# A change to a kernel

A Trainium2 kernel in raw Bass. Each change is traced through the code before it is run; then its result is given, and at the end why.

## The inputs

From the reference program:

~~~python
kernel_name = 'mk_conv_preact_d4_conv_nchw64_r2_4673d9'
~~~

The reference program's inputs, by name, type and shape:

~~~text
x: float32 [8, 32, 128, 128]
L0_conv_conv_w: float32 [32, 32, 3, 3]
L0_conv_conv_b: float32 [32]
L0_conv_bn_gamma: float32 [32]
L0_conv_bn_beta: float32 [32]
L0_conv_filt_x: float32 [1, 1, 3, 3]
L0_conv_filt_y: float32 [1, 1, 3, 3]
L1_conv_weight: float32 [32, 32, 3, 3]
L1_conv_bias: float32 [32]
L1_conv_op_w: float32 [81, 9]
L1_conv_op_b: float32 [81]
L2_conv_gate_w: float32 [1]
L2_conv_gate_b: float32 [1]
L3_conv_w1r: float32 [32, 32, 16, 16]
L3_conv_w1i: float32 [32, 32, 16, 16]
L3_conv_w2r: float32 [32, 32, 16, 16]
L3_conv_w2i: float32 [32, 32, 16, 16]
L3_conv_conv_w: float32 [32, 32, 3, 3]
L3_conv_conv_b: float32 [32]
~~~

## The kernel

This version passes the check below. Parts that the changes do not touch are left out, as marked.

~~~python
from contextlib import ExitStack
import concourse.bass as bass
from concourse import mybir
F32 = mybir.dt.float32
BF16 = mybir.dt.bfloat16
ALU = mybir.AluOpType
ACT = mybir.ActivationFunctionType
AX = mybir.AxisListType
B, C, H, W = 8, 32, 128, 128
P = 128
G = P // C
RB = H // G
PW = W + 2
PLANE = (H + 2) * PW
TAIL = 8
CR = 4
CHUNKS = RB // CR
SPAN = CR * PW
NPX = CR * W
TAPS = 9
STACKS = 3
COMBOS = 21
ITEMS = 2 * COMBOS
MODES = 16
KX = 2 * MODES
BIAS_ROWS = 3
PAIRS = [(0, 0), (1, 0), (2, 0), (0, 1), (1, 1), (0, 2)]
KROWS = BIAS_ROWS + TAPS * len(PAIRS)
GN_EPS = BN_EPS = 1e-5
MAG_EPS = 1e-6
TRING = 6
START = 1
NORM_SLOTS = ((14, 70), (143, 157))
EVAC_CREDIT = 1
TANH_CREDIT = 1
MIX_CREDIT = 2
SLOTS = CHUNKS * COMBOS
BATCH_ITEMS = 2 * SLOTS
LEAD = 2
QC = C // 4
CSPAN = (CR + 2) * PW
YPW = W + 4
CONST = {}
# ... lines 44 to 48 left out
NCONST = _at
def pool_item(i):
    if any(first <= i // 2 < last for first, last in NORM_SLOTS):
        return i % 2 == 1
    return i % 10 in (1, 4, 7)
# ... lines 54 to 58 left out
def stack_of(s):
    return s // 9 if s < 18 else 2
class Ticks:
    def __init__(self, eng, sem, base=0):
        self.eng, self.sem, self.base, self.n = eng, sem, base, 0
    def inc(self, ins):
        ins.then_inc(self.sem, 1)
        self.n += 1
        return ins
    def wait(self):
        self.eng.wait_ge(self.sem, START + self.base + self.n)
def four_layers(nc, x, conv0_w, conv0_b, bn_gamma, bn_beta, filt_x, filt_y, conv1_w, mix1_w, conv1_b, op_rows,
                gate_w, gate_b, w1r, w1i, w2r, w2i, conv3_w, conv3_b, consts, out):
    def dram(name, shape, dt=F32):
        return nc.dram_tensor(name, shape, dt, kind="Internal")
    PADDED = C * PLANE + TAIL
# ... lines 75 to 78 left out
    rows_dram = dram("rows_dram", (B, KROWS - BIAS_ROWS, H * PW), BF16)
# ... lines 80 to 85 left out
    def image_rows(t, b):
        flat = t.ap()[bass.ds(b, 1), 0:C * PLANE].rearrange("a (c h w) -> (a h) c w", c=C, w=PW)
        return flat
    def window(t, b, channels, first, n):
        planes = bass.AP(tensor=t, offset=0, ap=[[PADDED, B], [PLANE, channels], [RB * PW, G], [1, (RB - CR + 2) * PW + 2 + SPAN]])
        return planes[bass.ds(b, 1), :, :, bass.ds(first, n)].rearrange("a c g n -> (a c) g n")
    with ExitStack() as ctx:
        def sb(name, shape, dt=F32):
            return ctx.enter_context(nc.sbuf_tensor(name, shape, dt))
        def once(name):
            return ctx.enter_context(nc.semaphore(name))
        counted = []
        def sem(name):
            counted.append(once(name))
            return counted[-1]
        xh = sb("xh", [P, C, W])
        xn = sb("xn", [P, C, PW])
        tmp = sb("tmp", [P, C, W])
        ypb = sb("ypb", [P, C * YPW])
        stack = sb("stack", [P, 2, STACKS, G, SPAN])
        cstack = sb("cstack", [3 * C, G, CSPAN])
        norms = sb("norms", [P, 2, G, SPAN], BF16)
        ring = sb("ring", [P, TRING, 2 * NPX])
        lo = sb("lo", [P, 2, NPX])
        lo3 = sb("lo3", [P, NPX])
        sq = sb("sq", [P, NPX])
        k = sb("k", [P, NCONST])
        circ = sb("circ", [P, 8, P])
        opw = sb("opw", [P, COMBOS, P], BF16)
# ... lines 115 to 144 left out
        ps = ctx.enter_context(nc.psum_tensor("ps", [P, 8, NPX], F32))
        SUM, SIDE = 4, 6
        yp = ypb[:, :].rearrange("p (c w) -> p c w", c=C)
        z = ypb[:, 0:C * 2 * KX].rearrange("p (c r x) -> p c r x", c=C, r=2)
        stackf = stack[:, :, :, :, :].rearrange("p a s g n -> p (a s g n)")
        ringf = ring[:, :, :].rearrange("p a n -> p (a n)")
        stack0 = [stackf[0:3 * C, G * CSPAN * n:G * CSPAN * (n + 1)].rearrange("p (g n) -> p g n", g=G) for n in range(4)]
        op_in = stackf[0:KROWS, 0:COMBOS * P]
        shift = ringf[:, 4096:4096 + 5 * P].rearrange("p (a n) -> p a n", a=5)
        bst = ringf[:, 5120:5120 + B * CHUNKS * 6].rearrange("p (n s) -> p n s", s=6)
        op_rest = ringf[0:KROWS, 0:COMBOS * P]
        wm = stackf[:, 0:4 * C * 64].rearrange("p (r t o m) -> p r t o m", r=2, t=2, o=C)
        ys = ringf[:, 0:2048].rearrange("p (a b m) -> p a b m", a=8, b=B)
        v2 = stackf[0:KX, 0:C * B * 2 * MODES].rearrange("p (o b m) -> p o b m", o=C, b=B)
        v2b = xn[0:KX, :, :].rearrange("p c w -> p (c w)")[:, 0:C * 2 * MODES].rearrange("p (o m) -> p o m", o=C)
        u = ringf[:, 2048:4096].rearrange("p (m n) -> p m n", m=C // 2)
        xh2 = ypb[:, 0:C * W].rearrange("p (c w) -> p c w", c=C)
        tmp2 = stackf[:, C * B * 2 * MODES:C * B * 2 * MODES + C * W].rearrange("p (c w) -> p c w", c=C)
        def const(name, rows=P):
            a, b = CONST[name]
            return k[0:rows, a:b]
# ... lines 166 to 170 left out
            def __init__(self, name):
                self.stats, self.mean, self.dev, self.var, self.shifted, self.root, self.out = (
                    sem(f"{name}_{s}") for s in ("stats", "mean", "dev", "var", "shifted", "root", "out"))
        gn0, gn1, gn2, gn3 = Norm("gn0"), Norm("gn1"), Norm("gn2"), Norm("gn3")
        const_loaded, par_loaded, zero_ready, init_done, op_ready, filt_ready = (once(n) for n in (
            "const_loaded", "par_loaded", "zero_ready", "init_done", "op_ready", "filt_ready"))
        border_done = sem("border_done")
        step0, head_step, tail_step = sem("step0"), sem("head_step"), sem("tail_step")
        x_loaded, xn0_stored, conv0_mm, conv0_evac, conv0_stat = (sem(n) for n in ("x_loaded", "xn0_stored", "conv0_mm", "conv0_evac", "conv0_stat"))
        stack0_loaded = [sem(f"stack0_loaded{n}") for n in range(4)]
        y_stored = [sem("y_stored0"), sem("y_stored1")]
        bn_dev, bn_mat, bn_var, bn_sd, bn_ready = (once(n) for n in ("bn_dev", "bn_mat", "bn_var", "bn_sd", "bn_ready"))
        xh_loaded, y_loaded, bn_applied, relu_done, c5_mm, c3_mm, c3_sq, c5_used, c3_used = (sem(n) for n in (
# ... lines 184 to 187 left out
        stack_loaded, norms_loaded = [sem("stack_loaded0"), sem("stack_loaded1")], [sem("norms_loaded0"), sem("norms_loaded1")]
        spread_mm, tanh_done, prod_dve, prod_pool, mix_mm, sum_evac = (sem(n) for n in (
            "spread_mm", "tanh_done", "prod_dve", "prod_pool", "mix_mm", "sum_evac"))
# ... lines 191 to 200 left out
        out_stored = [sem("out_stored0"), sem("out_stored1")]
        def settle(eng):
            eng.nop(nofuse=True)
        block = ctx.enter_context(nc.Block())
        PARS = 14
        BORDERS = (2 * (2 * 2 + 1) + 4) * B
        HALF = CHUNKS // 2
        pool_items = sum(pool_item(n) for n in range(BATCH_ITEMS))
        dve_items = BATCH_ITEMS - pool_items
        LOAD_STACK = 16 * 4 * STACKS
        LOAD_CONV = 16 * 3
        X2_SLOT, NORM2_SLOT, GRAY_SLOT, ATT_SLOT = 14, 18, 31, 42
        NORM3_SLOT, DFT_SLOT = 50, 62
        BN_SLOT, RELU_SLOT, FILT_SLOT, FILT_STEP = 64, 71, 75, 8
        NORM1_SLOT, CHAN_SLOT = 141, 151
        NEXT_SLOT = 158
        @block.sync
        def _(sp):
            def rows_in(tile, image, loaded):
                rows = image.rearrange("a c h w -> (a h) c w")
                for h0 in (0, H // 2):
                    sp.dma_start(tile[h0:h0 + H // 2, :, :], rows[h0:h0 + H // 2]).then_inc(loaded, 16)
            def at(t, b):
                return t[bass.ds(b, 1)]
            def conv_window(dst, src, b, chunk, loaded):
                for dx in range(3):
                    sp.dma_start(dst[C * dx:C * dx + C, :, :], window(src, b, C, chunk * CR * PW + dx, CSPAN)).then_inc(loaded, 16)
            def layer1_chunk(b, chunk):
                par = chunk % 2
                for j in range(4 * STACKS):
                    s, q = divmod(j, 4)
                    dy, dx = divmod(min(j, 8), 3)
                    sp.dma_start(stack[C * q:C * q + C, par, s, :, :],
                                 window(pad1, b, C, (chunk * CR + dy) * PW + dx, SPAN)).then_inc(stack_loaded[par], 16)
                rows = rows_dram.ap()[bass.ds(b, 1)].rearrange("a k (g n) -> (a k) g n", g=G)
                sp.dma_start(norms[BIAS_ROWS:KROWS, par, :, :], rows[:, :, chunk * SPAN:chunk * SPAN + SPAN]).then_inc(norms_loaded[par], 16)
            sp.dma_start(k[:, :], consts[:, 0:NCONST]).then_inc(const_loaded, 16)
            sp.dma_start(ringf[:, 4096:4096 + 5 * P], consts[:, NCONST:NCONST + 5 * P]).then_inc(const_loaded, 16)
            for dst, src in ((op_in, op_rows), (w_mix[:, :, :], mix1_w), (w_conv[:, 0, :, :], conv0_w), (w_conv1[:, :, :], conv1_w),
                             (w_conv[:, 1, :, :], conv3_w), (bias[:, 0:1], conv0_b), (bias[:, 1:2], conv1_b), (bias[:, 2:3], conv3_b),
                             (gam[:, 0:C], bn_gamma.partition_broadcast(P)), (gam[:, C:2 * C], bn_beta.partition_broadcast(P)),
                             (fil[:, 0:TAPS], filt_x.partition_broadcast(P)), (fil[:, TAPS:], filt_y.partition_broadcast(P)),
# ... lines 243 to 246 left out
            for b in range(B):
# ... lines 248 to 252 left out
                                 rp[0:3, 0, :]).then_inc(border_done, 16)
                for pad in (pad0, pad1, pad3):
                    sp.dma_start(pad.ap()[b:b + 1, C * PLANE:PADDED], tmp[0:1, 0, 0:TAIL]).then_inc(border_done, 16)
                sp.dma_start(parts_dram.ap()[b:b + 1, 3 * PLANE:], rp[0:1, 0, 0:TAIL]).then_inc(border_done, 16)
            sp.wait_ge(border_done, START + 16 * BORDERS)
            sp.wait_ge(op_ready, 1)
            def store_padded0(b):
                sp.wait_ge(gn0.out, START + b + 1)
                sp.dma_start(image_rows(pad0, b)[1:H + 1], xn[:, :, :]).then_inc(xn0_stored, 16)
            def pass1(b, last):
                sp.wait_ge(xn0_stored, START + 16 * (b + 1))
                settle(sp)
                for chunk in range(CHUNKS):
# ... lines 266 to 278 left out
            for par in range(2):
                sp.wait_ge(y_stored[par], START + 16 * B * HALF)
            def load_y(h):
                rows_in(tmp, at(y_dram, h), y_loaded)
            def load_x(h):
                rows_in(xh, at(x, h), xh_loaded)
            def store_x1(h):
                sp.wait_ge(gn1.stats, START + h + 1)
                sp.dma_start(x1_dram[bass.ds(h, 1)].rearrange("a c h w -> (a h) c w"), xh[:, :, :]).then_inc(x1_stored, 16)
            def store_xn1(h):
                sp.wait_ge(gn1.out, START + h + 1)
                sp.dma_start(image_rows(pad1, h)[1:H + 1], xn[:, :, :]).then_inc(xn1_stored, 16)
            def store_norms(h):
                sp.wait_ge(norm_split, START + h + 1)
                own = parts_dram.ap()[bass.ds(h, 1), 0:3 * PLANE].rearrange("a (c h w) -> (a h) c w", c=3, w=PW)
                sp.dma_start(own[1:H + 1], rp[:, :, :]).then_inc(parts_stored, 16)
            def spread_norms(h):
# ... lines 296 to 298 left out
                for n, (_, part) in enumerate(PAIRS):
                    for dy in range(3):
                        r0 = TAPS * n + 3 * dy
                        first = part * PLANE + dy * PW
                        sp.dma_start(rows_dram.ap()[bass.ds(h, 1), r0:r0 + 3].rearrange("a k n -> (a k) n"),
                                     shifted[bass.ds(h, 1), :, first:first + H * PW].rearrange("a k n -> (a k) n")).then_inc(rows_stored, 16)
            def first_chunk(h):
                sp.wait_ge(xn1_stored, START + 16 * (h + 1))
# ... lines 307 to 317 left out
            def store_x3(t):
                sp.wait_ge(x3_done, START + 4 * (t + 1))
                sp.dma_start(x3_dram[bass.ds(t, 1)].rearrange("a c h w -> (a h) c w"), xh[:, :, :]).then_inc(x3_stored, 16)
# ... lines 321 to 339 left out
            def tail_steps(t, c, heads):
                if c == 5:
                    tail_loads(t, heads)
                if c == NORM3_SLOT:
                    store_x3(t)
                if c == DFT_SLOT:
                    store_xn3(t)
                if c >= FILT_SLOT - 5 and (c - FILT_SLOT + 5) % FILT_STEP == 0 and (c - FILT_SLOT + 5) // FILT_STEP < CHUNKS:
                    conv3_chunk(t, (c - FILT_SLOT + 5) // FILT_STEP)
            def head_steps(h, c):
                if c == NORM3_SLOT + 1:
                    sp.wait_ge(x3_done, START + 4 * (h - 1))
                    sp.wait_ge(x1_stored, START + 16 * h)
                    settle(sp)
                    load_y(h)
                if c == DFT_SLOT + 1:
                    sp.wait_ge(x3_stored, START + 16 * (h - 1))
                    sp.wait_ge(gn3.out, START + h - 1)
                    settle(sp)
                    load_x(h)
                if c == NORM1_SLOT + 1:
                    store_x1(h)
                if c == CHAN_SLOT - 1:
                    store_xn1(h)
                if c == CHAN_SLOT + 4:
                    store_norms(h)
                    spread_norms(h)
                if c == NEXT_SLOT:
                    sp.wait_ge(mix_mm, START + MIX_CREDIT + h * SLOTS - COMBOS)
                    first_chunk(h)
# ... lines 370 to 403 left out
            with sp.Fori(0, B // 2) as i:
# ... lines 405 to 409 left out
                for par, (xt, lt) in enumerate(((xh, tmp), (xh2, tmp2))):
                    sp.wait_ge(out_done, START + 8 * (2 * i + par + 1))
                    settle(sp)
                    sp.dma_start(out[bass.ds(2 * i + par, 1)].rearrange("a c h w -> (a h) c w"), xt[:, :, :]).then_inc(out_stored[par], 16)
            for par in range(2):
                sp.wait_ge(out_stored[par], START + 16 * B // 2)
        @block.tensor
        def _(pe):
# ... lines 418 to 422 left out
            def group_vars(gn, n):
# ... lines 424 to 426 left out
                m.then_inc(gn.var, 1)
            def conv(layer, tile, bank, done, rows=(0, 1, 2)):
                for dy in rows:
                    for g in range(G):
# ... lines 431 to 450 left out
            pass1(B - 1, True)
            pe.wait_ge(bn_dev, 1)
            pe.matmul(ps[:, 0, 0:1], const("same_o"), bagg[:, 0:1], start=True, stop=True).then_inc(bn_mat, 1)
            pe.wait_ge(bn_dev, 2)
            pe.matmul(ps[:, 1, 0:2 * C], const("quarter"), bexp[:, :], start=True, stop=True).then_inc(bn_mat, 1)
            pe.wait_ge(filt_ready, 1)
            pe.wait_ge(op_ready, 1)
            pe.wait_ge(bn_ready, 1)
            def filter5(h, n, d0, d1):
                if d0 == 0:
                    pe.wait_ge(relu_done, START + 4 * h + n // 2 + 1)
                    pe.wait_ge(c5_used, START + 8 * h + n)
                for d in range(d0, d1):
                    m = pe.matmul(ps[:, SIDE, :], circ[:, d, :], yp[:, 4 * n:4 * n + 4, 4 - d:4 - d + W], start=d == 0, stop=d == 4)
                if d1 == 5:
                    m.then_inc(c5_mm, 1)
            def filter3(h, n, d0, d1, after):
# ... lines 468 to 473 left out
                if d1 == 3:
                    m.then_inc(c3_mm, 1)
            def conv3_chunk(t, chunk, dy, head):
                if dy == 0:
                    pe.wait_ge(cstack_loaded, START + LOAD_CONV * (t * CHUNKS + chunk + 1))
                    if head is not None:
                        pe.wait_ge(c3_sq, START + 8 * head + chunk)
                    pe.wait_ge(conv3_evac, START + t * CHUNKS + chunk)
                conv(1, cstack, SIDE + 1, conv3_mm, (dy,))
# ... lines 483 to 502 left out
            def dft_columns(t):
# ... lines 504 to 511 left out
                m.then_inc(dftw_mm, 1)
            def head_steps(h, c, conv0):
                n, part = divmod(c - FILT_SLOT, FILT_STEP)
                if 0 <= n < 8 and part < 5:
                    if c == FILT_SLOT and conv0 is not None:
                        pe.wait_ge(dftw_copy, START + 3 * (h - 1))
                    filter5(h, n, part, part + 1)
                if 0 <= n < 8 and part >= 5:
                    filter3(h, n, part - 5, part - 4, None if conv0 is None else conv0 + n + 1)
                if c == NORM1_SLOT + 2:
                    pe.wait_ge(c5_used, START + 8 * (h + 1))
                    group_means(gn1, h)
                if c == NORM1_SLOT + 3:
                    group_vars(gn1, h)
            def tail_steps(t, c, head):
                if c == NORM2_SLOT + 5:
                    group_means(gn2, t)
                if c == NORM2_SLOT + 6:
                    group_vars(gn2, t)
                if c == GRAY_SLOT + 5:
                    blur(t)
                if c == GRAY_SLOT + 7:
                    sobel(t)
                if c == NORM3_SLOT + 5:
                    group_means(gn3, t)
                if c == NORM3_SLOT + 6:
                    group_vars(gn3, t)
                if c >= DFT_SLOT and (c - DFT_SLOT) % 2 == 0 and (c - DFT_SLOT) // 2 < 4:
                    dft_rows(t, (c - DFT_SLOT) // 2)
                if c == DFT_SLOT + 8:
                    dft_columns(t)
                n, part = divmod(c - FILT_SLOT, FILT_STEP)
                if 0 <= n < CHUNKS and part in (1, 2, 3):
                    conv3_chunk(t, n, part - 1, head)
            def layer1(b, tail, head):
                def spread(b, c, halves=(0, 1)):
                    chunk, s = divmod(c, COMBOS)
                    par = chunk % 2
                    if s == 0 and 0 in halves:
                        pe.wait_ge(norms_loaded[par], START + 16 * (b * HALF + chunk // 2 + 1))
                    for half in halves:
                        n = 2 * c + half
                        pe.wait_ge(tanh_done, START + b * BATCH_ITEMS + n)
                        settle(pe)
                        for e in range(2):
                            m = pe.matmul(ps[:, 2 * half + e, :], opw[:, s, :],
                                          norms[:, par, 2 * half + e, :].rearrange("p (r w) -> p r w", w=PW)[:, :, 0:W], start=True, stop=True)
                        m.then_inc(spread_mm, 1)
                def mix(c):
                    chunk, s = divmod(c, COMBOS)
                    par = chunk % 2
                    if s == 0:
                        pe.wait_ge(stack_loaded[par], START + LOAD_STACK * (b * HALF + chunk // 2 + 1))
                        pe.wait_ge(sum_evac, START + b * CHUNKS + chunk)
                        for n in range(STACKS):
                            for g in range(G):
                                pe.matmul(ps[C * g:C * g + C, SUM + par, :], w_conv1[:, n, :],
                                          stack[:, par, n, g, :].rearrange("p (r w) -> p r w", w=PW)[:, :, 0:W], start=n == 0, stop=False)
                    pool = sum(pool_item(n) for n in range(2 * c + 2))
                    pe.wait_ge(prod_dve, START + b * dve_items + 2 * c + 2 - pool)
                    pe.wait_ge(prod_pool, START + b * pool_items + pool)
                    for g in range(G):
                        m = pe.matmul(ps[C * g:C * g + C, SUM + par, :], w_mix[:, s, :],
                                      ring[:, (2 * c + g // 2) % TRING, NPX * (g % 2):NPX * (g % 2) + NPX], start=False, stop=s == COMBOS - 1)
                    m.then_inc(mix_mm, 1)
                if not tail:
                    for c in range(LEAD):
                        spread(b, c)
                for c in range(SLOTS):
                    for half in range(2):
                        if c + LEAD < SLOTS:
                            spread(b, c + LEAD, (half,))
                        elif head:
                            spread(b + 1, c + LEAD - SLOTS, (half,))
                        if head and half == 0:
                            head_steps(b + 1, c, (b - 1) * CHUNKS if tail else None)
                    if tail:
                        tail_steps(b - 1, c, b + 1 if head else None)
                    mix(c)
            for c in range(SLOTS):
                head_steps(0, c, None)
            layer1(0, False, True)
            with pe.Fori(1, B - 1) as b:
                layer1(b, True, True)
            layer1(B - 1, True, False)
# ... lines 597 to 639 left out
        def _(act):
            def rows_of(image, b, chunk):
                return image[bass.ds(b, 1)].rearrange("a c (g r) w -> g (a c) (r w)", g=G)[:, :, chunk * NPX:chunk * NPX + NPX]
# ... lines 643 to 653 left out
            def group_root(gn, n):
                act.wait_ge(gn.shifted, START + n + 1)
                nc.scalar.activation(rstd[:, :], sd[:, :], ACT.Sqrt).then_inc(gn.root, 1)
# ... lines 657 to 661 left out
            def gradient(h, n):
                act.wait_ge(c3_mm, START + 8 * h + n + 1)
                act.wait_ge(c3_used, START + 8 * h + n)
                nc.scalar.activation(sq[:, :], ps[:, SIDE + 1, :], ACT.Square).then_inc(c3_sq, 1)
            def squares(h, q):
                act.wait_ge(gn1.out, START + h + 1)
                nc.scalar.activation(tmp[:, QC * q:QC * q + QC, :], xn[:, QC * q:QC * q + QC, 1:W + 1], ACT.Square).then_inc(norm_sq, 1)
            def head_steps(h, c):
                if 0 <= c - RELU_SLOT < 4:
                    relu(h, c - RELU_SLOT)
                n, part = divmod(c - FILT_SLOT - FILT_STEP, FILT_STEP)
                if 0 <= n < 8 and part == 0:
                    gradient(h, n)
                if c == NORM1_SLOT + 4:
                    group_root(gn1, h)
                if 0 <= c - NORM1_SLOT - 9 < 4:
                    squares(h, c - NORM1_SLOT - 9)
                if c == CHAN_SLOT + 3:
                    act.wait_ge(norm_sum, START + 4 * (h + 1))
                    nc.scalar.activation(rn[:, :], r2[:, :], ACT.Sqrt).then_inc(norm_root, 1)
# ... lines 682 to 687 left out
            def tail_steps(t, c):
                if c == NORM2_SLOT + 7:
                    group_root(gn2, t)
                if c == NORM3_SLOT + 7:
                    group_root(gn3, t)
                if c == GRAY_SLOT + 6:
                    act.wait_ge(dog_mm, START + t + 1)
                    nc.scalar.copy(dog[:, 1:W + 1], ps[:, SIDE + 1, 0:W]).then_inc(dog_copy, 1)
                if c == GRAY_SLOT + 8:
                    act.wait_ge(sob_mm, START + t + 1)
                    nc.scalar.activation(r2[:, :], ps[:, SIDE, 0:W], ACT.Square)
                    nc.scalar.activation(rn[:, :], ps[:, SIDE + 1, 0:W], ACT.Square).then_inc(sob_sq, 1)
                if c == GRAY_SLOT + 9:
                    act.wait_ge(mag_sum, START + t + 1)
                    nc.scalar.activation(rn[:, :], ra[:, :], ACT.Sqrt).then_inc(mag_root, 1)
                    act.wait_ge(mag_root, START + t + 1)
                    nc.scalar.activation(r2[:, :], rn[:, :], ACT.Tanh, scale=gate_h[:, 0:1], bias=gate_h[:, 1:2]).then_inc(att_tanh, 1)
                if c > DFT_SLOT and (c - DFT_SLOT) % 2 == 1 and (c - DFT_SLOT) // 2 < 4:
                    n = (c - DFT_SLOT) // 2
                    act.wait_ge(dfth_mm, START + 4 * t + n + 1)
                    nc.scalar.copy(z[:, QC * n:QC * n + QC, :, :].rearrange("p c r x -> p (c r x)"), ps[:, SIDE, :]).then_inc(dfth_copy, 1)
                if c == RELU_SLOT:
                    act.wait_ge(dftw_mm, START + t + 1)
                    spectrum = ps[:, SIDE, 0:8 * 2 * MODES].rearrange("p (x r y) -> p r x y", x=8, r=2)
                    for n, (r, sign) in enumerate(((1, -1.0), (0, 1.0), (1, 1.0))):
                        nc.scalar.activation(cs[:, n, :, :, :, bass.ds(t, 1)].rearrange("p t x y b -> p (t x) (y b)"),
                                             spectrum[:, r, :, :], ACT.Copy, scale=sign).then_inc(dftw_copy, 1)
                n, part = divmod(c - FILT_SLOT, FILT_STEP)
                if 0 <= n < CHUNKS and part == 4:
                    conv3_out(t, n)
            def layer1(b, tail, head):
                def sum_out(b, chunk):
                    par = chunk % 2
                    act.wait_ge(mix_mm, START + MIX_CREDIT + b * SLOTS + (chunk + 1) * COMBOS)
                    act.wait_ge(l1_stored[par], START + 16 * (b * HALF + chunk // 2))
                    nc.scalar.activation(lo[:, par, :], ps[:, SUM + par, :], ACT.Identity, bias=bias[:, 1:2]).then_inc(sum_evac, 1)
                    act.wait_ge(sum_evac, START + EVAC_CREDIT + b * CHUNKS + chunk + 1)
                    act.dma_start(rows_of(l1_dram, b, chunk), lo[:, par, :]).then_inc(l1_stored[par], 16)
                for c in range(SLOTS):
                    for half in range(2):
                        n = 2 * c + half
                        act.wait_ge(spread_mm, START + b * BATCH_ITEMS + n + 1)
                        act.wait_ge(mix_mm, START + b * SLOTS + c)
                        nc.scalar.activation(ring[:, n % TRING, :], ps[:, 2 * half:2 * half + 2, :].rearrange("p a n -> p (a n)"),
                                             ACT.Tanh).then_inc(tanh_done, 1)
                    chunk, s = divmod(c, COMBOS)
                    if s == 3 and chunk:
                        sum_out(b, chunk - 1)
                    elif s == 3 and tail:
                        sum_out(b - 1, CHUNKS - 1)
                    if tail:
# ... lines 739 to 757 left out
            with act.Fori(0, B) as b:
                act.wait_ge(idfth_mm, START + 2 * b)
                nc.scalar.copy(v2b, v2[:, :, bass.ds(b, 1), :].rearrange("p o b m -> p (o b) m")).then_inc(slice_done, 1)
                for half in range(2):
                    act.wait_ge(idfth_mm, START + 2 * b + half + 1)
# ... lines 763 to 766 left out
        def product(eng, b, n):
            chunk, s, half = n // ITEMS, n % ITEMS // 2, n % 2
            par = chunk % 2
            eng.wait_ge(tanh_done, START + TANH_CREDIT + b * BATCH_ITEMS + n + 1)
            eng.wait_ge(stack_loaded[par], START + LOAD_STACK * (b * HALF + chunk // 2 + 1))
            pixels = stack[:, par, stack_of(s), 2 * half:2 * half + 2, :].rearrange("p g (r w) -> p (g r) w", w=PW)[:, :, 0:W]
            slot = ring[:, n % TRING, :].rearrange("p (r w) -> p r w", w=W)
            return eng.tensor_tensor(slot, slot, pixels, ALU.mult)
        @block.gpsimd
        def _(pool):
            for s in counted:
                pool.sem_inc(s, START)
            for s, credit in ((conv0_evac, EVAC_CREDIT), (conv0_stat, EVAC_CREDIT), (sum_evac, EVAC_CREDIT),
                              (tanh_done, TANH_CREDIT), (mix_mm, MIX_CREDIT)):
                pool.sem_inc(s, credit)
            nc.gpsimd.memset(powers[:, :], -0.5)
            nc.gpsimd.memset(bsm[:, 6:7], 0.0).then_inc(init_done, 1)
            pool.wait_ge(init_done, 1)
            def group_root(gn, n):
                pool.wait_ge(gn.shifted, START + n + 1)
                nc.gpsimd.tensor_tensor(rstd[:, :], sd[:, :], powers[:, :], ALU.pow).then_inc(gn.root, 1)
            def pass1(b, last):
                if not last:
                    group_root(gn0, b + 1)
            group_root(gn0, 0)
            with pool.Fori(0, B - 1) as b:
                pass1(b, False)
            pool.wait_ge(bn_var, 1)
            nc.gpsimd.tensor_tensor(rstd[:, :], sd[:, :], powers[:, :], ALU.pow).then_inc(bn_sd, 1)
            with pool.Fori(0, B) as b:
                for n in range(BATCH_ITEMS):
                    if pool_item(n):
                        product(nc.gpsimd, b, n).then_inc(prod_pool, 1)
        @block.vector
        def _(dve):
            def quarter(tile, q):
                return tile[:, QC * q:QC * q + QC, :]
# ... lines 804 to 821 left out
            GN_TICKS = 4
            def group_shift(gn, n):
                dve.wait_ge(gn.var, START + n + 1)
                nc.vector.tensor_scalar(sd[:, :], ps[:, SIDE, 0:C], GN_EPS, None, ALU.add).then_inc(gn.shifted, 1)
            def normalise(gn, n, q, t=None):
                if q == 0:
                    dve.wait_ge(gn.root, START + n + 1)
# ... lines 829 to 840 left out
            t = Ticks(dve, step0)
            t.inc(nc.vector.memset(opw[:, :, :], 0.0))
            t.wait()
            dve.wait_ge(const_loaded, 32)
            dve.wait_ge(par_loaded, 16 * PARS)
            nc.vector.tensor_scalar(gate_h[:, :], gate[:, :], 0.5, None, ALU.mult)
            parts = const("parts", KROWS)
            opf = opw[0:KROWS, :, :].rearrange("p s n -> p (s n)")
            t.inc(nc.vector.tensor_copy(opf, op_in))
            t.wait()
            t.inc(nc.vector.tensor_tensor(op_in, op_in, opf, ALU.subtract))
            t.wait()
            t.inc(nc.vector.tensor_scalar(op_rest, opf, parts[:, 0:1], None, ALU.mult))
            t.wait()
# ... lines 855 to 860 left out
            t.wait()
            nc.vector.memset(bsm[:, 1:2], 0.0).then_inc(op_ready, 1)
            t.inc(nc.vector.tensor_tensor(f3[:, :], fil[:, 0:TAPS], fil[:, TAPS:], ALU.subtract))
            t.inc(nc.vector.memset(f5[:, :, :], 0.0))
# ... lines 865 to 941 left out
            HEAD_TICKS, TAIL_TICKS = GN_TICKS + 5, 2 * GN_TICKS + 3
            def head_steps(h, c, t, first=False):
                if 0 <= c - BN_SLOT < 4:
                    q = c - BN_SLOT
                    if q == 0:
                        dve.wait_ge(y_loaded, START + 32 * (h + 1))
                    for ch in range(QC * q, QC * q + QC):
                        m = nc.vector.tensor_scalar(tmp[:, ch, :], tmp[:, ch, :], bn_a[:, ch:ch + 1], bn_b[:, ch:ch + 1], ALU.mult, ALU.add)
                    m.then_inc(bn_applied, 1)
                n, part = divmod(c - FILT_SLOT, FILT_STEP)
                if 0 <= n < 8 and part == 5:
                    if n == 0:
                        dve.wait_ge(xh_loaded, START + 32 * (h + 1))
                    dve.wait_ge(c5_mm, START + 8 * h + n + 1)
                    xs = xh[:, 4 * n:4 * n + 4, :].rearrange("p c w -> p (c w)")
                    nc.vector.tensor_tensor(xs, xs, ps[:, SIDE, :], ALU.add).then_inc(c5_used, 1)
                n, part = divmod(c - FILT_SLOT - FILT_STEP, FILT_STEP)
                if 0 <= n < 8 and part == 0:
                    dve.wait_ge(c3_sq, START + 8 * h + n + 1)
                    dve.wait_ge(c5_used, START + 8 * h + n + 1)
                    xs = xh[:, 4 * n:4 * n + 4, :].rearrange("p c w -> p (c w)")
                    nc.vector.tensor_tensor(xs, xs, sq[:, :], ALU.add).then_inc(c3_used, 1)
                if 0 <= n < 8 and n % 2 == 1 and part == 1:
                    dve.wait_ge(c3_used, START + 8 * h + n + 1)
                    group_stats(gn1, n // 2)
                if c == NORM1_SLOT + 2:
                    group_deviations(gn1, h, t)
                if c == NORM1_SLOT + 3:
                    group_shift(gn1, h)
                if 0 <= c - NORM1_SLOT - 4 < 4:
                    q = c - NORM1_SLOT - 4
                    if q == 0 and not first:
                        dve.wait_ge(xn3_stored, START + 48 * (h - 1))
                        dve.wait_ge(dfth_mm, START + 4 * (h - 1))
                    m = normalise(gn1, h, q, t)
                    if q == 3:
                        t.inc(m)
                        t.wait()
                        for col in (0, PW - 1):
                            m = nc.vector.memset(xn[:, :, col:col + 1], 0.0)
                        m.then_inc(gn1.out, 1)
                if c == CHAN_SLOT + 2:
                    dve.wait_ge(norm_sq, START + 4 * (h + 1))
                    for q in range(4):
                        nc.vector.tensor_reduce(r2[:, 32 * q:32 * q + 32], tmp[:, :, 32 * q:32 * q + 32].rearrange("p c w -> p w c"),
                                                AX.X, ALU.add).then_inc(norm_sum, 1)
                if c == CHAN_SLOT + 3:
                    dve.wait_ge(norm_root, START + h + 1)
                    dve.wait_ge(parts_stored, START + 16 * h)
                    nc.vector.tensor_copy(rp[:, 0, 1:W + 1], rn[:, :]).then_inc(head_step, 1)
                    t.n += 1
                    t.wait()
                    t.inc(nc.vector.tensor_tensor(ra[:, :], rn[:, :], rp[:, 0, 1:W + 1], ALU.subtract))
                    t.wait()
                    t.inc(nc.vector.tensor_copy(rp[:, 1, 1:W + 1], ra[:, :]))
                    t.wait()
                    nc.vector.tensor_tensor(r2[:, :], ra[:, :], rp[:, 1, 1:W + 1], ALU.subtract).then_inc(norm_split_in, 1)
                    dve.wait_ge(norm_split_in, START + h + 1)
                    nc.vector.tensor_copy(rp[:, 2, 1:W + 1], r2[:, :]).then_inc(norm_split, 1)
            def tail_steps(t_, c, t, heads):
                if 0 <= c - X2_SLOT < 4:
                    q = c - X2_SLOT
                    if q == 0:
                        dve.wait_ge(x1_loaded, START + 32 * (t_ + 1))
                        dve.wait_ge(l1_loaded, START + 32 * (t_ + 1))
                    nc.vector.tensor_tensor(quarter(xh, q), quarter(xh, q), quarter(tmp, q), ALU.add).then_inc(x2_done, 1)
                if 0 <= c - NORM2_SLOT - 1 < 4:
                    q = c - NORM2_SLOT - 1
                    dve.wait_ge(x2_done, START + 4 * t_ + q + 1)
                    group_stats(gn2, q)
                if c == NORM2_SLOT + 5:
                    group_deviations(gn2, t_, t)
                if c == NORM2_SLOT + 6:
                    group_shift(gn2, t_)
                if 0 <= c - NORM2_SLOT - 8 < 4:
                    q = c - NORM2_SLOT - 8
                    if q == 0:
                        dve.wait_ge(xn1_stored, START + 16 * heads)
                        dve.wait_ge(norm_sq, START + 4 * heads)
                    m = normalise(gn2, t_, q, t)
                    if q == 3:
                        m.then_inc(gn2.out, 1)
                if 0 <= c - GRAY_SLOT < 4:
                    q = c - GRAY_SLOT
                    dve.wait_ge(gn2.out, START + t_ + 1)
                    nc.vector.tensor_reduce(gray[:, 2 + 32 * q:34 + 32 * q], xn[:, :, 1 + 32 * q:33 + 32 * q].rearrange("p c w -> p w c"),
                                            AX.X, ALU.add).then_inc(gray_done, 1)
                if c == GRAY_SLOT + 8:
                    dve.wait_ge(sob_sq, START + t_ + 1)
                    nc.vector.scalar_tensor_tensor(out=ra[:, :], in0=r2[:, :], scalar=MAG_EPS, in1=rn[:, :], op0=ALU.add, op1=ALU.add).then_inc(mag_sum, 1)
                if c == GRAY_SLOT + 10:
                    dve.wait_ge(att_tanh, START + t_ + 1)
                    nc.vector.tensor_scalar(ra[:, :], r2[:, :], 0.5, 1.5, ALU.mult, ALU.add).then_inc(gain_done, 1)
                if 0 <= c - ATT_SLOT < 4:
                    q = c - ATT_SLOT
                    dve.wait_ge(gain_done, START + t_ + 1)
                    gain = ra[:, :].rearrange("p (a w) -> p a w", a=1).to_broadcast([P, QC, W])
                    nc.vector.tensor_tensor(quarter(tmp, q), xn[:, QC * q:QC * q + QC, 1:W + 1], gain, ALU.mult).then_inc(att_mul, 1)
                if 0 <= c - ATT_SLOT - 4 < 4:
                    q = c - ATT_SLOT - 4
                    dve.wait_ge(att_mul, START + 4 * t_ + q + 1)
                    nc.vector.tensor_tensor(quarter(xh, q), quarter(xh, q), quarter(tmp, q), ALU.add).then_inc(x3_done, 1)
                if 0 <= c - NORM3_SLOT - 1 < 4:
                    q = c - NORM3_SLOT - 1
                    dve.wait_ge(x3_done, START + 4 * t_ + q + 1)
                    group_stats(gn3, q)
                if c == NORM3_SLOT + 5:
                    group_deviations(gn3, t_, t)
                if c == NORM3_SLOT + 6:
                    group_shift(gn3, t_)
                if 0 <= c - NORM3_SLOT - 8 < 4:
                    q = c - NORM3_SLOT - 8
                    m = normalise(gn3, t_, q, t)
                    if q == 3:
                        t.inc(m)
                        t.wait()
                        nc.vector.tensor_copy(xn[:, :, 0:1], xn[:, :, W:W + 1])
                        nc.vector.tensor_copy(xn[:, :, PW - 1:PW], xn[:, :, 1:2]).then_inc(gn3.out, 1)
# ... lines 1060 to 1082 left out
            with dve.Fori(0, B // 2) as i:
                for par, (xt, lt) in enumerate(((xh, tmp), (xh2, tmp2))):
# ... lines 1085 to 1087 left out
                    for half in range(2):
                        dve.wait_ge(idftw_mm, START + 2 * b + half + 1)
                        for q in range(4):
                            def pick(tile):
                                return tile[:, 16 * half:16 * half + 16, :].rearrange("p (n q) w -> p n q w", q=4)[:, :, q, :]
                            g = ps[:, 4 + q, :].rearrange("p (n w) -> p n w", n=4)
                            nc.vector.tensor_tensor(pick(lt), pick(lt), g, ALU.mult).then_inc(out_mul, 1)
                            dve.wait_ge(out_mul, START + 8 * b + 4 * half + q + 1)
                            nc.vector.tensor_tensor(pick(xt), pick(xt), pick(lt), ALU.add).then_inc(out_done, 1)
def _by_column(w_oikk):
    import numpy as np
    return np.transpose(w_oikk, (3, 1, 2, 0)).reshape(3 * C, 3, C)
def _stacked(w_oikk):
    import numpy as np
    w = np.transpose(w_oikk.reshape(C, C, TAPS), (2, 1, 0))
    r = np.zeros((4, C, STACKS, C), w.dtype)
    for j in range(TAPS):
        r[j % 4, :, j // 4, :] = w[j]
    return r.reshape(P, STACKS, C)
def _constants():
    import numpy as np
    k = np.zeros((P, NCONST + 5 * P), np.float64)
    def put(name, a):
        lo, hi = CONST[name]
        k[:a.shape[0], lo:hi] = a
    h = np.arange(P)
    put("mean", np.full((P, P), 1.0 / (2 * H)))
    put("var", np.full((P, P), 1.0 / (H * W)))
    put("same_o", (h[:, None] % C == h[None, :] % C) / G)
    put("quarter", np.full((P, P), 1.0 / G))
    put("eye_o", (h[:, None] % C == np.arange(C)[None, :]) * 1.0)
    k[:, NCONST:] = np.concatenate([h[:, None] == (h[None, :] - a) % H for a in range(5)], 1) * 1.0
    ax = np.arange(5) - 2.0
    g = [np.exp(-(ax[:, None] ** 2 + ax[None, :] ** 2) / (2.0 * s * s)) for s in (1.0, 2.0)]
    k5 = (g[0] / g[0].sum() - g[1] / g[1].sum()) / C
    band = lambda col, r: sum(col[d] * (h[:, None] == h[None, :] + d - r) for d in range(len(col)))
    put("dog", np.concatenate([band(k5[:, d], 2) for d in range(5)], 1))
    sob = [(-1, -2, -1), (1, 2, 1), (-1, 0, 1), (-2, 0, 2), (-1, 0, 1)]
    put("sobel", np.concatenate([band(c, 1) for c in sob], 1))
    kx = np.concatenate([np.arange(MODES), np.arange(H - MODES, H)])
    th = 2 * np.pi * np.outer(h, kx) / H
    put("dft_h", np.concatenate([np.cos(th), -np.sin(th)], 1))
    ky = np.arange(MODES)
    tw = 2 * np.pi * np.outer(h, ky) / W
    put("dft_w", np.concatenate([np.cos(tw), -np.sin(tw), np.sin(tw), np.cos(tw)], 1))
    put("idft_h", np.concatenate([np.cos(th.T), np.sin(th.T)], 1))
    a = (np.where(ky == 0, 1.0, 2.0) / (H * W))[:, None]
    cw, sw = a * np.cos(tw.T), a * np.sin(tw.T)
    put("idft_w", np.tile(np.concatenate([cw, -sw, -sw, -cw], 0), (2, 1)))
    put("parts", np.array([[float(p == r) for p in range(3)] for r in range(BIAS_ROWS)]
                          + [[float(p == wp) for p in range(3)] for wp, _ in PAIRS for _ in range(TAPS)]))
    return k.astype(np.float32)
def kernel(**inputs):
    import numpy as np
    import concourse.bacc as _bacc
    from concourse.bass_utils import run_bass_kernel_spmd as _run
    v = {n: np.asarray(a) for n, a in inputs.items()}
    op_w, op_b = v["L1_conv_op_w"], v["L1_conv_op_b"]
    w1 = v["L1_conv_weight"].reshape(C, C, TAPS)
    op_rows = np.zeros((KROWS, COMBOS, 4, C), np.float32)
    mix = np.zeros((4, C, COMBOS, C), np.float32)
    for s in range(COMBOS):
        for q in range(4):
            if tap_pair(s, q) is None:
                continue
            j, kk = tap_pair(s, q)
            op_rows[:BIAS_ROWS, s, q, :] = op_b[TAPS * j + kk]
            for n in range(len(PAIRS)):
                op_rows[BIAS_ROWS + TAPS * n:BIAS_ROWS + TAPS * n + TAPS, s, q, :] = op_w[TAPS * j + kk][:, None]
            mix[q, :, s, :] = w1[:, :, kk]
    tile4 = lambda a: np.tile(a.reshape(C, 1), (G, 1))
    arrays = {
        "x": v["x"], "conv0_w": _by_column(v["L0_conv_conv_w"]), "conv0_b": tile4(v["L0_conv_conv_b"]),
        "bn_gamma": v["L0_conv_bn_gamma"], "bn_beta": v["L0_conv_bn_beta"],
        "filt_x": v["L0_conv_filt_x"].reshape(TAPS), "filt_y": v["L0_conv_filt_y"].reshape(TAPS),
        "conv1_w": _stacked(np.transpose(v["L1_conv_weight"], (1, 0, 2, 3))), "mix1_w": mix.reshape(P, COMBOS, C),
        "conv1_b": tile4(v["L1_conv_bias"]), "op_rows": op_rows.reshape(KROWS, COMBOS * P),
        "gate_w": v["L2_conv_gate_w"], "gate_b": v["L2_conv_gate_b"],
        "w1r": v["L3_conv_w1r"], "w1i": v["L3_conv_w1i"], "w2r": v["L3_conv_w2r"], "w2i": v["L3_conv_w2i"],
        "conv3_w": _by_column(v["L3_conv_conv_w"]), "conv3_b": tile4(v["L3_conv_conv_b"]), "consts": _constants(),
    }
    nc = _bacc.Bacc("TRN2", target_bir_lowering=False, num_devices=1)
    given, args = {}, []
    for name, a in arrays.items():
        a = np.ascontiguousarray(a)
        given["in_" + name] = a
        args.append(nc.dram_tensor("in_" + name, a.shape, mybir.dt.from_np(a.dtype), kind="ExternalInput").ap())
    args.append(nc.dram_tensor("out_0", (B, C, H, W), F32, kind="ExternalOutput").ap())
    four_layers(nc, *args)
    r = _run(nc, [given], core_ids=[0])
    return r.results[0]["out_0"]
~~~

## The check

Each version is built for the chip and then run in the instruction-level simulator with its race detector on. The run must end, and the outputs must be finite and agree with the reference within bounds. A version can fail by a data race, a semaphore race, a deadlock, NaN or inf, wrong values, a read of memory that it has not written, or a refusal by the build. The simulator fills memory that was never written with NaN and refuses most reads of bytes that still belong to an earlier tile.

## Change 1, to the kernel above

~~~diff
--- before.py
+++ after.py
@@ -33,6 +33,7 @@
 NORM_SLOTS = ((14, 70), (143, 157))
 EVAC_CREDIT = 1
 TANH_CREDIT = 1
+PROD_CREDIT = 2
 MIX_CREDIT = 2
 SLOTS = CHUNKS * COMBOS
 BATCH_ITEMS = 2 * SLOTS
@@ -104,7 +105,7 @@
         ypb = sb("ypb", [P, C * YPW])
         stack = sb("stack", [P, 2, STACKS, G, SPAN])
         cstack = sb("cstack", [3 * C, G, CSPAN])
-        norms = sb("norms", [P, 2, G, SPAN], BF16)
+        norms = sb("norms", [P, 2, G // 2, SPAN], BF16)
         ring = sb("ring", [P, TRING, 2 * NPX])
         lo = sb("lo", [P, 2, NPX])
         lo3 = sb("lo3", [P, NPX])
@@ -149,10 +150,10 @@
         stackf = stack[:, :, :, :, :].rearrange("p a s g n -> p (a s g n)")
         ringf = ring[:, :, :].rearrange("p a n -> p (a n)")
         stack0 = [stackf[0:3 * C, G * CSPAN * n:G * CSPAN * (n + 1)].rearrange("p (g n) -> p g n", g=G) for n in range(4)]
-        op_in = stackf[0:KROWS, 0:COMBOS * P]
+        op_in = stackf[:, 0:COMBOS * P]
         shift = ringf[:, 4096:4096 + 5 * P].rearrange("p (a n) -> p a n", a=5)
         bst = ringf[:, 5120:5120 + B * CHUNKS * 6].rearrange("p (n s) -> p n s", s=6)
-        op_rest = ringf[0:KROWS, 0:COMBOS * P]
+        op_rest = ringf[:, 0:COMBOS * P]
         wm = stackf[:, 0:4 * C * 64].rearrange("p (r t o m) -> p r t o m", r=2, t=2, o=C)
         ys = ringf[:, 0:2048].rearrange("p (a b m) -> p a b m", a=8, b=B)
         v2 = stackf[0:KX, 0:C * B * 2 * MODES].rearrange("p (o b m) -> p o b m", o=C, b=B)
@@ -207,6 +208,10 @@
         HALF = CHUNKS // 2
         pool_items = sum(pool_item(n) for n in range(BATCH_ITEMS))
         dve_items = BATCH_ITEMS - pool_items
+        def dve_before(n):
+            if n < 0:
+                return dve_before(n + BATCH_ITEMS) - dve_items
+            return sum(not pool_item(i) for i in range(n))
         LOAD_STACK = 16 * 4 * STACKS
         LOAD_CONV = 16 * 3
         X2_SLOT, NORM2_SLOT, GRAY_SLOT, ATT_SLOT = 14, 18, 31, 42
@@ -232,8 +237,10 @@
                     dy, dx = divmod(min(j, 8), 3)
                     sp.dma_start(stack[C * q:C * q + C, par, s, :, :],
                                  window(pad1, b, C, (chunk * CR + dy) * PW + dx, SPAN)).then_inc(stack_loaded[par], 16)
-                rows = rows_dram.ap()[bass.ds(b, 1)].rearrange("a k (g n) -> (a k) g n", g=G)
-                sp.dma_start(norms[BIAS_ROWS:KROWS, par, :, :], rows[:, :, chunk * SPAN:chunk * SPAN + SPAN]).then_inc(norms_loaded[par], 16)
+                rows = rows_dram.ap()[bass.ds(b, 1)].rearrange("a k (i e n) -> (a k) e i n", i=G // 2, e=2)
+                for e in range(2):
+                    sp.dma_start(norms[64 * e + BIAS_ROWS:64 * e + KROWS, par, :, :],
+                                 rows[:, e, :, chunk * SPAN:chunk * SPAN + SPAN]).then_inc(norms_loaded[par], 16)
             sp.dma_start(k[:, :], consts[:, 0:NCONST]).then_inc(const_loaded, 16)
             sp.dma_start(ringf[:, 4096:4096 + 5 * P], consts[:, NCONST:NCONST + 5 * P]).then_inc(const_loaded, 16)
             for dst, src in ((op_in, op_rows), (w_mix[:, :, :], mix1_w), (w_conv[:, 0, :, :], conv0_w), (w_conv1[:, :, :], conv1_w),
@@ -548,14 +555,18 @@
                     chunk, s = divmod(c, COMBOS)
                     par = chunk % 2
                     if s == 0 and 0 in halves:
-                        pe.wait_ge(norms_loaded[par], START + 16 * (b * HALF + chunk // 2 + 1))
+                        pe.wait_ge(norms_loaded[par], START + 32 * (b * HALF + chunk // 2 + 1))
                     for half in halves:
                         n = 2 * c + half
-                        pe.wait_ge(tanh_done, START + b * BATCH_ITEMS + n)
+                        if pool_item((n - 2) % BATCH_ITEMS):
+                            pe.wait_ge(tanh_done, START + b * BATCH_ITEMS + n)
+                        else:
+                            pe.wait_ge(prod_dve, START + PROD_CREDIT + b * dve_items + dve_before(n - 1))
                         settle(pe)
                         for e in range(2):
-                            m = pe.matmul(ps[:, 2 * half + e, :], opw[:, s, :],
-                                          norms[:, par, 2 * half + e, :].rearrange("p (r w) -> p r w", w=PW)[:, :, 0:W], start=True, stop=True)
+                            m = pe.matmul(ps[:, 2 * half + e, :], opw[64 * e:64 * e + KROWS, s, :],
+                                          norms[64 * e:64 * e + KROWS, par, half, :].rearrange("p (r w) -> p r w", w=PW)[:, :, 0:W],
+                                          start=True, stop=True)
                         m.then_inc(spread_mm, 1)
                 def mix(c):
                     chunk, s = divmod(c, COMBOS)
@@ -568,7 +579,7 @@
                                 pe.matmul(ps[C * g:C * g + C, SUM + par, :], w_conv1[:, n, :],
                                           stack[:, par, n, g, :].rearrange("p (r w) -> p r w", w=PW)[:, :, 0:W], start=n == 0, stop=False)
                     pool = sum(pool_item(n) for n in range(2 * c + 2))
-                    pe.wait_ge(prod_dve, START + b * dve_items + 2 * c + 2 - pool)
+                    pe.wait_ge(prod_dve, START + PROD_CREDIT + b * dve_items + 2 * c + 2 - pool)
                     pe.wait_ge(prod_pool, START + b * pool_items + pool)
                     for g in range(G):
                         m = pe.matmul(ps[C * g:C * g + C, SUM + par, :], w_mix[:, s, :],
@@ -727,9 +738,12 @@
                     for half in range(2):
                         n = 2 * c + half
                         act.wait_ge(spread_mm, START + b * BATCH_ITEMS + n + 1)
-                        act.wait_ge(mix_mm, START + b * SLOTS + c)
-                        nc.scalar.activation(ring[:, n % TRING, :], ps[:, 2 * half:2 * half + 2, :].rearrange("p a n -> p (a n)"),
-                                             ACT.Tanh).then_inc(tanh_done, 1)
+                        spread_out = ps[:, 2 * half:2 * half + 2, :].rearrange("p a n -> p (a n)")
+                        if pool_item(n):
+                            act.wait_ge(mix_mm, START + b * SLOTS + c)
+                            nc.scalar.activation(ring[:, n % TRING, :], spread_out, ACT.Tanh).then_inc(tanh_done, 1)
+                        else:
+                            nc.scalar.activation(spread_out, spread_out, ACT.Tanh).then_inc(tanh_done, 1)
                     chunk, s = divmod(c, COMBOS)
                     if s == 3 and chunk:
                         sum_out(b, chunk - 1)
@@ -771,13 +785,17 @@
             eng.wait_ge(stack_loaded[par], START + LOAD_STACK * (b * HALF + chunk // 2 + 1))
             pixels = stack[:, par, stack_of(s), 2 * half:2 * half + 2, :].rearrange("p g (r w) -> p (g r) w", w=PW)[:, :, 0:W]
             slot = ring[:, n % TRING, :].rearrange("p (r w) -> p r w", w=W)
-            return eng.tensor_tensor(slot, slot, pixels, ALU.mult)
+            if pool_item(n):
+                return eng.tensor_tensor(slot, slot, pixels, ALU.mult)
+            eng.wait_ge(mix_mm, START + b * SLOTS + n // 2)
+            weights = ps[:, 2 * half:2 * half + 2, :].rearrange("p a (r w) -> p (a r) w", w=W)
+            return eng.tensor_tensor(slot, weights, pixels, ALU.mult)
         @block.gpsimd
         def _(pool):
             for s in counted:
                 pool.sem_inc(s, START)
             for s, credit in ((conv0_evac, EVAC_CREDIT), (conv0_stat, EVAC_CREDIT), (sum_evac, EVAC_CREDIT),
-                              (tanh_done, TANH_CREDIT), (mix_mm, MIX_CREDIT)):
+                              (tanh_done, TANH_CREDIT), (prod_dve, PROD_CREDIT), (mix_mm, MIX_CREDIT)):
                 pool.sem_inc(s, credit)
             nc.gpsimd.memset(powers[:, :], -0.5)
             nc.gpsimd.memset(bsm[:, 6:7], 0.0).then_inc(init_done, 1)
@@ -844,8 +862,8 @@
             dve.wait_ge(const_loaded, 32)
             dve.wait_ge(par_loaded, 16 * PARS)
             nc.vector.tensor_scalar(gate_h[:, :], gate[:, :], 0.5, None, ALU.mult)
-            parts = const("parts", KROWS)
-            opf = opw[0:KROWS, :, :].rearrange("p s n -> p (s n)")
+            parts = const("parts")
+            opf = opw[:, :, :].rearrange("p s n -> p (s n)")
             t.inc(nc.vector.tensor_copy(opf, op_in))
             t.wait()
             t.inc(nc.vector.tensor_tensor(op_in, op_in, opf, ALU.subtract))
@@ -1134,8 +1152,9 @@
     a = (np.where(ky == 0, 1.0, 2.0) / (H * W))[:, None]
     cw, sw = a * np.cos(tw.T), a * np.sin(tw.T)
     put("idft_w", np.tile(np.concatenate([cw, -sw, -sw, -cw], 0), (2, 1)))
-    put("parts", np.array([[float(p == r) for p in range(3)] for r in range(BIAS_ROWS)]
-                          + [[float(p == wp) for p in range(3)] for wp, _ in PAIRS for _ in range(TAPS)]))
+    rows = np.array([[float(p == r) for p in range(3)] for r in range(BIAS_ROWS)]
+                    + [[float(p == wp) for p in range(3)] for wp, _ in PAIRS for _ in range(TAPS)])
+    put("parts", np.concatenate([rows, np.zeros((P // 2 - KROWS, 3)), rows], 0))
     return k.astype(np.float32)
 def kernel(**inputs):
     import numpy as np
@@ -1144,7 +1163,7 @@
     v = {n: np.asarray(a) for n, a in inputs.items()}
     op_w, op_b = v["L1_conv_op_w"], v["L1_conv_op_b"]
     w1 = v["L1_conv_weight"].reshape(C, C, TAPS)
-    op_rows = np.zeros((KROWS, COMBOS, 4, C), np.float32)
+    op_rows = np.zeros((P, COMBOS, 4, C), np.float32)
     mix = np.zeros((4, C, COMBOS, C), np.float32)
     for s in range(COMBOS):
         for q in range(4):
@@ -1154,6 +1173,7 @@
             op_rows[:BIAS_ROWS, s, q, :] = op_b[TAPS * j + kk]
             for n in range(len(PAIRS)):
                 op_rows[BIAS_ROWS + TAPS * n:BIAS_ROWS + TAPS * n + TAPS, s, q, :] = op_w[TAPS * j + kk][:, None]
+            op_rows[P // 2:P // 2 + KROWS, s, q, :] = op_rows[:KROWS, s, q, :]
             mix[q, :, s, :] = w1[:, :, kk]
     tile4 = lambda a: np.tile(a.reshape(C, 1), (G, 1))
     arrays = {
@@ -1161,7 +1181,7 @@
         "bn_gamma": v["L0_conv_bn_gamma"], "bn_beta": v["L0_conv_bn_beta"],
         "filt_x": v["L0_conv_filt_x"].reshape(TAPS), "filt_y": v["L0_conv_filt_y"].reshape(TAPS),
         "conv1_w": _stacked(np.transpose(v["L1_conv_weight"], (1, 0, 2, 3))), "mix1_w": mix.reshape(P, COMBOS, C),
-        "conv1_b": tile4(v["L1_conv_bias"]), "op_rows": op_rows.reshape(KROWS, COMBOS * P),
+        "conv1_b": tile4(v["L1_conv_bias"]), "op_rows": op_rows.reshape(P, COMBOS * P),
         "gate_w": v["L2_conv_gate_w"], "gate_b": v["L2_conv_gate_b"],
         "w1r": v["L3_conv_w1r"], "w1i": v["L3_conv_w1i"], "w2r": v["L3_conv_w2r"], "w2i": v["L3_conv_w2i"],
         "conv3_w": _by_column(v["L3_conv_conv_w"]), "conv3_b": tile4(v["L3_conv_conv_b"]), "consts": _constants(),
~~~

### Trace

1. The diff in order.
 - `PROD_CREDIT = 2` is new.
 - `norms` shrinks to `[P, 2, G // 2, SPAN]`.
 - `op_in` and `op_rest` take all 128 partitions.
 - `dve_before(n)` is a new Python count.
 - SP loads `norms` with two DMAs, at partitions 3..56 and 67..120.
 - PE `spread`: 32 per chunk on `norms_loaded`; the bank wait becomes `tanh_done` or `prod_dve`; operands start at partition `64 * e`.
 - `mix` adds the credit to its `prod_dve` wait.
 - ACT: Tanh of a non-pool item is in place in PSUM, without the `mix_mm` wait.
 - `product`: VectorE reads PSUM and waits on `mix_mm`.
 - GpSimd adds the credit.
 - `parts`, `op_rows` and their shapes are duplicated at row 64.

2. Set-up shapes. KROWS = 3 + 9*6 = 57, so the second copy is rows 64..120. `rows` concatenated is 57 + 7 + 57 = 121 rows, and `put` accepts that. `op_rows` is (128, 21*128), matching `op_in` `[128, 2688]`. `op_rest` covers `ringf` 0..2687, below `shift` at 4096. The number of parameter DMAs is unchanged. Closed.

3. Which image group reaches which bank? The source is `"a k (i e n) -> (a k) e i n"`, so g = 2i + e. The matmul into bank `2 * half + e` reads `norms[64e.., par, half]`, that is g = 2*half + e, as before. Both DMAs add 32 per chunk, and the PE waits for 32*(k+1). The bias rows 0..2 and 64..66 of `norms` are written in lines left out, so whether 64..66 hold ones cannot be read.

4. Matmul legality. Both operands start at partition 0 or 64, with K = 57. The two row tiles write different banks (0 and 1, or 2 and 3). The Trainium skill's PSUM page states that different row tiles must not access one bank at the same time; here the banks differ. It also states that matmuls complete in program order, so the increment on e = 1 covers e = 0.

5. New PSUM operands. ACT reads and writes fp32 in PSUM, which is allowed. VectorE takes one PSUM tensor and one SBUF tensor, within the one-PSUM-input limit. GpSimd still gets the `ring` form, because `product` branches on `pool_item(n)`. Closed by that branch.

6. Ring slot reuse. Item n writes slot n % 6, last used by n - 6, in slot c - 3. The wait `mix_mm >= START + b*SLOTS + n//2` with credit 2 means mixes through c - 3 are complete. DVE now makes that wait for its items and ACT for pool items. No overwrite.

7. PSUM reuse, values. BATCH_ITEMS = 336.
 - n = 0: n-2 maps to 334, 334 % 10 = 4, a pool item, so the wait is `tanh_done >= START`.
 - n = 1: 335 is a DVE item, `dve_before(0)` = 0, so all earlier batches' products are required. The credit meets it when b = 0.
 - n = 162: 160 is a DVE item, and `dve_before(161)` includes product 160.
 - n = 335: 333 is a DVE item, and product 333 is required.
 Each bank pair is freed by its last reader. No race and no collision between ACT, DVE and PE here.

8. Can these new waits form a cycle? Start with mixes alone. In PE iteration c, `spread` of items 2c+4 and 2c+5 needs products 2c+2 and 2c+3, each only where it is a DVE item. Those need tanhs whose spreads were issued in iteration c-1, and mixes through c-2. Both precede the wait, so products alone make no cycle.

9. The DVE queue also carries `head_steps` and `tail_steps`, and the Trainium skill gives VectorE a strict FIFO. In the PE loop the order is `spread(b, c + LEAD, (0,))`, then `head_steps(b + 1, c, ...)`, then `spread(..., (1,))`, tail steps, `mix(c)`. Before the change the first spread waited for ACT's tanh of slot c+1. It may now wait for DVE's product of slot c+1. Does any DVE step of slot c wait for a PE step of slot c?

10. Filters first: `filter5` ends at part 4 on PE and DVE consumes it at part 5, one slot later. PE iteration 79 needs product 160 of slot 80 before the slot 79 filter; DVE's slot 80 step needs that filter. This is safe only if DVE issues product 160 before its slot 80 steps. The DVE loop is left out (1060 to 1082), so this one stays undecided.

11. Group norm is tighter. PE: `if c == NORM1_SLOT + 3: group_vars(gn1, h)`, with `m.then_inc(gn.var, 1)`. DVE: `if c == NORM1_SLOT + 3: group_shift(gn1, h)`, whose printed first line is `dve.wait_ge(gn.var, START + n + 1)`. Both are slot 144. Run batch 0, h = 1, c = 144:
 - PE first reaches `spread(0, 146, (0,))`, n = 292. Item 290 is in slot 145, inside (143, 157); 290 % 2 = 0, so it is not a pool item.
 - PE waits `prod_dve >= START + 2 + dve_before(291)`, which counts product 290, DVE's slot 145.
 - DVE in slot 144 waits `gn1.var >= START + 2`. Only one increment exists, from `head_steps(0, ...)`; the second is PE's `group_vars` after that spread.
 PE waits for DVE slot 145, and DVE slot 144 waits for PE.

12. Could credit or other increments open it? `gn1.var` gets only START. `prod_dve` gets credit 2, but the wait adds the same 2. Both hold exact counts.

13. Does a same-slot pair come even earlier? At c = 143 PE's `group_means` follows spread n = 290, which needs product 288 of slot 144; `group_deviations` on DVE at 143 is partly left out, and presumably takes that mean. Tail steps repeat it at slot 24: spread 52 needs product 50 of slot 25, while `group_shift(gn2, ...)` sits at DVE slot 24. The cycle is open only if the unseen DVE loop issues products of slot c+1 ahead of the steps of slot c. ACT's printed loop works on slot c's items in slot c, and nothing printed suggests a lead on DVE.

14. Weighing: layout, credits and bank ownership hold. The unseen bias rows are a smaller risk. The strongest finding is the wait cycle between PE's spread and DVE's group-norm step, met in the first layer-1 batch around slots 143 and 144, on every schedule if DVE takes products and steps slot by slot. The forecast is a deadlock, qualified by the unseen DVE loop.

Verdict before the run: it deadlocks (chance of passing: 35 in 100).

### Result

The version deadlocked.

~~~text
DeadlockException: Deadlock detected!
simulate(): machine quiescent with 12 timeline(s) still parked — deadlock:
  Core 0: PE waits for DVE, DVE waits for PE.
  The program has branches, so an instruction said to be still to come may never run.
  Core 0: PE is stuck at I-4433 (EventSemaphore, just before kernel.py:567): prod_dve (Sem178) is 181 and must be >= 182. DVE I-19353 (TensorTensor, kernel.py:792) would add 1, but comes 7 instructions after I-19341, where DVE is stuck; 439 more instructions would add to it.
  Core 0: DVE is stuck at I-19341 (TensorCopy, kernel.py:829): gn1_mean (Sem108) is 2 and must be >= 3. PE I-4439 (Matmult, kernel.py:428) would add 1, but comes 5 instructions after I-4433, where PE is stuck; 1 more instruction would add to it.
  Core 0: PL is stuck at I-17780 (EventSemaphore, just before kernel.py:789): tanh_done (Sem177) 
~~~

## Trying a fix

Step 13 found this cycle: `prod_dve` 181 against 182 is its product 288, and `gn1_mean` 2 against 3 is slot 143, h = 1. A repair must issue PE's steps of slot c before the spreads that wait on slot c+1's products; `tail_steps` has the same slip.

~~~diff
--- before.py
+++ after.py
@@ -590,4 +590,8 @@
                         spread(b, c)
                 for c in range(SLOTS):
+                    if head:
+                        head_steps(b + 1, c, (b - 1) * CHUNKS if tail else None)
+                    if tail:
+                        tail_steps(b - 1, c, b + 1 if head else None)
                     for half in range(2):
                         if c + LEAD < SLOTS:
@@ -595,8 +599,4 @@
                         elif head:
                             spread(b + 1, c + LEAD - SLOTS, (half,))
-                        if head and half == 0:
-                            head_steps(b + 1, c, (b - 1) * CHUNKS if tail else None)
-                    if tail:
-                        tail_steps(b - 1, c, b + 1 if head else None)
                     mix(c)
             for c in range(SLOTS):
~~~

Before its steps of slot c, PE now needs products only through slot c; the count 181 shows product 286 already issued when DVE stopped in slot 143. Odd items around the norm steps belong to GpSimd, so the order of halves on DVE does not matter there. Side-bank reuse may have leaned on the old spread waits, and the bias rows at 64 may be unset. Both look less likely than a pass. Chance of passing: 82 in 100.

The patched version passed the check.

The run confirms that moving both step calls ahead of the spreads ends the deadlock, in the check only and not on a chip. The patch cures the fault and keeps every part of the change. It gives up PE issuing the lead spreads ahead of the waits inside `head_steps` and `tail_steps`. Reordering PE is not the only possible repair, as "must" has it: VectorE's steps that wait for PE's step of the same slot could be placed a slot later instead. Neither move was tested alone, so the need for the `tail_steps` one is not proven. That VectorE issues products before tail steps was a guess at left-out lines.

## Why change 1 failed

The deciding rule shows in the message: each engine issues its stream in order, and each missing increment comes behind the instruction where its engine is stuck. The old wait on `tanh_done` was for ACT's tanh of slot c+1, whose own wait needs the mixes only through slot c-2, and ACT's steps of slot c, which stand ahead of it, need VectorE's and PE's steps only through slot c-1, so no VectorE product of slot c or later; the same order of spread and steps was therefore safe before the change. A chip would hang too; the Trainium skill's page on debugging hangs lists unsatisfiable semaphore waits as a cause.

The trace in hindsight. The forecast was right. Step 9 asked the deciding question, step 11 showed the form of the cycle, and step 13 named the pair that is met.

Step 11's state, "Run batch 0, h = 1, c = 144", is not reached: its wait would be 1 + 2 + 180 = 183, while the stop comes one slot earlier.

Step 13 rested on a guess about `group_deviations` ("presumably takes that mean"); the message confirms that VectorE waits there for the mean. Steps 10 and 13 left the VectorE order open. The 178 finished products include item 286, so this product of slot 143 precedes the slot's head step, and the run got past slots 79 and 80.

The bias-row doubt of step 3 was not settled by the deadlock. The patched version leaves those rows as they were and passes, so in the simulator they did not spoil the result.

To carry over. When a wait in a software-pipelined loop moves from one engine's counter to another's, check each step that the waiting engine issues after it, in the same iteration or a later one: if the newly awaited engine needs that step, directly or through another engine, before it can reach the awaited increment, the engines deadlock.
